# A change to a kernel

A Trainium2 kernel in Tile. Each change is traced through the code before it is run; then its result is given, and at the end why.

## The inputs

From the reference program:

~~~python
kernel_name = 'mk_recurrent_d1_jaxref_r4_6f8e87'
~~~

The reference program's inputs, by name, type and shape:

~~~text
L0_attn_x: float32 [4, 512, 512]
L0_attn_w_qkv: float32 [512, 1536]
L0_attn_w_out: float32 [512, 512]
L0_attn_q_gamma: float32 [32]
L0_attn_k_gamma: float32 [32]
L0_ffn_wq_gate: int32 [1408, 512]
L0_ffn_s_gate: float32 [1408]
L0_ffn_wq_up: int32 [1408, 512]
L0_ffn_s_up: float32 [1408]
L0_ffn_wq_down: int32 [512, 1408]
L0_ffn_s_down: float32 [512]
~~~

## The kernel

This version passes the check below. Parts that the changes do not touch are left out, as marked.

~~~python
from contextlib import ExitStack
import numpy as np
import concourse.bass as bass
import concourse.tile as tile
from concourse import mybir
from concourse.bass import ts
from concourse.masks import make_identity
from concourse._compat import with_exitstack
F32 = mybir.dt.float32
F32R = mybir.dt.float32r
U32 = mybir.dt.uint32
I32 = mybir.dt.int32
AF = mybir.ActivationFunctionType
ALU = mybir.AluOpType
AX = mybir.AxisListType
PSUM = bass.MemoryType.PSUM
P = 128
B, N, D = 4, 512, 512
NH, HD = 16, 32
HID = 1408
NT = N // P
NC = D // P
NF = HID // P
HPG = P // HD
LN_EPS = 1e-5
RMS_EPS = 1e-6
THETA = 10000.0
ZERO_POINT = 128.0
BIG = 1e30
EXACT_MAX = 4096.0
def rope_table():
    exponent = np.arange(0, HD, 2, dtype=np.float32) / np.float32(HD)
    inv_freq = np.float32(1.0) / np.float32(THETA) ** exponent
    freqs = np.arange(N, dtype=np.float32)[:, None] * inv_freq[None, :]
    emb = np.concatenate((freqs, freqs), axis=-1)
    sign = np.where(np.arange(HD) < HD // 2, -1.0, 1.0).astype(np.float32)
    k = np.stack((np.cos(emb), np.sin(emb) * sign), axis=1)
    q = k * np.float32(-1.0 / np.sqrt(HD))
    return np.ascontiguousarray(np.stack((q, k), axis=1).astype(np.float32))
@with_exitstack
def interleaved(
    ctx: ExitStack,
    tc: tile.TileContext,
    x: bass.AP,
    w_qkv: bass.AP,
    w_out: bass.AP,
    q_gamma: bass.AP,
    k_gamma: bass.AP,
    wq_gate: bass.AP,
    s_gate: bass.AP,
    wq_up: bass.AP,
    s_up: bass.AP,
    wq_down: bass.AP,
    s_down: bass.AP,
    rope: bass.AP,
    out: bass.AP,
    wide: bass.AP,
):
    nc = tc.nc
    xf = x.rearrange("b t d -> (b t) d")
# ... lines 61 to 70 stand in the diff
    ps_v = ctx.enter_context(tc.tile_pool(name="ps_v", bufs=1, space=PSUM))
    ps_d = ctx.enter_context(tc.tile_pool(name="ps_d", bufs=1, space=PSUM))
    ctx.enter_context(tc.manual_schedule())
    def work(name):
        return wk.tile([P, N], F32, tag="wk", name=name)
    def bank_a(name):
        return ps_a.tile([P, 512], F32, tag="a", name=name)
    def bank_t(name):
# ... lines 79 to 84 stand in the diff
            xt = xp.tile([P, D], F32, tag="x", name=f"x_{b}_{t}")
            nc.sync.dma_start(xt, xf[ts(b * NT + t, P), :])
# ... lines 87 to 98 stand in the diff
        nc.scalar.dma_start(gam[:, i, 1, half:HD], g[0:half].partition_broadcast(P))
    tab = const.tile([P, NT, 2, 2, HD], F32, name="tab")
    nc.scalar.dma_start(tab, rope.rearrange("(t p) a c d -> p t a c d", p=P))
    srow = work("srow")
    at = 0
    for s in (s_gate, s_up):
        n = s.shape[0] // P
        nc.scalar.dma_start(srow[at : at + n, 0:P], s.rearrange("(c p) -> c p", p=P))
# ... lines 107 to 116 stand in the diff
        out=mask,
        in_=mask,
        compare_op=ALU.is_ge,
        fill=BIG,
        base=N - P,
        pattern=[[-1, N]],
        channel_multiplier=1,
    )
    wout = const.tile([P, NC, D], F32, name="wout")
    wgT = const.tile([P, NC, HID], F32R, name="wgT")
    wuT = const.tile([P, NC, HID], F32R, name="wuT")
    wdT = const.tile([P, NF, D], F32R, name="wdT")
    scales = const.tile([P, 2 * NF], F32, name="scales")
    def prepare_scales():
        tp = bank_t("sps")
        nc.tensor.transpose(tp[:, 0:at], srow[0:at, 0:P], ident[0:at, 0:at])
        nc.vector.tensor_copy(scales, tp[:, 0:at])
    def prepare_table():
        tab_f = tab.rearrange("p t a c d -> p t (a c d)")
        gam_f = gam.rearrange("p a c d -> p (a c d)")
        nc.vector.tensor_tensor(
# ... lines 138 to 193 stand in the diff
        nc.vector.tensor_reduce(row, largest, AX.X, ALU.max)
        tp = bank_t("largest_t")
# ... lines 196 to 208 stand in the diff
            st = small.tile([P, nc.vector.BN_STATS_DIM], F32, tag="st", name=f"st_{b}_{t}")
# ... lines 210 to 225 stand in the diff
        tp3 = tp.rearrange("p (c r) -> p c r", r=P)
# ... lines 227 to 299 stand in the diff
                bank = bank_a(f"sc_{self.id}_{j}")
# ... lines 301 to 308 stand in the diff
                self.banks.append(bank)
# ... lines 310 to 317 stand in the diff
                    in0=self.banks[j][:, : self.keys],
                    in1=mask[:, N - self.keys :],
                    scale=1.0,
                    scalar=3.0e38,
                    op0=ALU.add,
                    op1=ALU.min,
                    accum_out=least,
                )
                nc.scalar.activation(
                    pr,
                    pr,
                    AF.Exp,
                    bias=least,
                    scale=-1.0,
                    accum_out=self.sums[:, self.t, j : j + 1],
                )
                self.probs.append(pr)
        def turn(self, n, scalar):
            tp = bank_t(f"pt_{self.id}_{n}")
            pT = ptp.tile([P, N], F32, tag="pT", name=f"pT_{self.id}_{n}")
            for i in range(self.per):
                for k in range(self.t + 1):
                    nc.tensor.transpose(
                        tp[:, ts(i * (self.t + 1) + k, P)],
                        self.probs[n * self.per + i][:, ts(k, P)],
# ... lines 343 to 365 stand in the diff
                    )
        def spread_sums(self):
            nc.vector.reciprocal(self.sums, self.sums)
            self.spread = work(f"spread_{self.id}")
            nc.gpsimd.tensor_copy(
                heads(self.spread),
                self.sums.rearrange("p t j -> p (t j)")
                .unsqueeze(2)
                .to_broadcast([P, NT * HPG, HD]),
            )
        def divide(self):
            tp = bank_t(f"rt_{self.id}")
            for t in range(NT):
# ... lines 379 to 389 stand in the diff
            bank = bank_a(f"h{i}_{b}_{f}")
            for c in range(NC):
                for a in (xh, xl):
                    nc.tensor.matmul(
                        bank,
                        lhsT=w[:, c, ts(f, P)],
                        rhs=a[:, c, :],
                        start=(c == 0 and a is xh),
                        stop=(c == NC - 1 and a is xl),
# ... lines 399 to 412 stand in the diff
            for a in range(2):
                nc.tensor.matmul(
                    bank,
                    lhsT=h[:, i, a, ts(t, P)],
                    rhs=wdT[:, f, :],
                    start=(i == 0 and a == 0),
                    stop=(f == fs[-1] and a == 1),
                )
        def add():
            at = acc[:, t, :]
            if g == 0:
                nc.vector.tensor_copy(at, bank)
            else:
                nc.vector.tensor_tensor(at, bank, at, ALU.add)
            if g == NC - 1:
                nc.gpsimd.tensor_tensor(at, at, sdown, ALU.mult)
        return add
    def gate_all(b):
        for t in range(NT):
            nc.scalar.activation(acc[:, t, :], acc[:, t, :], AF.Silu)
    def project_out(b, t):
        xr = xp.tile([P, D], F32, tag="x", name=f"xr_{b}_{t}")
        nc.sync.dma_start(xr, xf[ts(b * NT + t, P), :])
        bank = bank_a(f"so_{b}_{t}")
# ... lines 437 to 443 stand in the diff
            )
        o = work(f"o_{b}_{t}")
# ... lines 446 to 575 stand in the diff
    last.divide()
    for t in range(NT):
        project_out(B - 1, t)
@with_exitstack
def in_float32(
    ctx: ExitStack,
    tc: tile.TileContext,
    x: bass.AP,
    w_qkv: bass.AP,
    w_out: bass.AP,
    q_gamma: bass.AP,
    k_gamma: bass.AP,
    wq_gate: bass.AP,
    s_gate: bass.AP,
    wq_up: bass.AP,
    s_up: bass.AP,
    wq_down: bass.AP,
    s_down: bass.AP,
    rope: bass.AP,
    out: bass.AP,
):
    nc = tc.nc
    xf = x.rearrange("b t d -> (b t) d")
    of = out.rearrange("b t d -> (b t) d")
    const = ctx.enter_context(tc.tile_pool(name="const", bufs=1))
    xp = ctx.enter_context(tc.tile_pool(name="xp", bufs=2 * NT))
    xtp = ctx.enter_context(tc.tile_pool(name="xtp", bufs=1))
    seq = ctx.enter_context(tc.tile_pool(name="seq", bufs=4))
    pp = ctx.enter_context(tc.tile_pool(name="pp", bufs=6))
    ptp = ctx.enter_context(tc.tile_pool(name="ptp", bufs=6))
    wk = ctx.enter_context(tc.tile_pool(name="wk", bufs=8))
    small = ctx.enter_context(tc.tile_pool(name="small", bufs=4))
    ps_acc = ctx.enter_context(tc.tile_pool(name="ps_acc", bufs=4, space=PSUM))
    ps_mm = ctx.enter_context(tc.tile_pool(name="ps_mm", bufs=3, space=PSUM))
    ps_pv = ctx.enter_context(tc.tile_pool(name="ps_pv", bufs=1, space=PSUM))
    def work(name, dtype=F32):
        return wk.tile([P, N], dtype, tag="wk", name=name)
# ... lines 613 to 617 left out
    def evacuate(dst, src):
        copies[0] += 1
        if copies[0] % 2:
            nc.vector.tensor_copy(dst, src)
        else:
            nc.scalar.copy(dst, src)
    def load_x(b):
        tiles = []
        for t in range(NT):
            xt = xp.tile([P, D], F32, tag="x", name=f"x_{b}_{t}")
            nc.sync.dma_start(xt, xf[ts(b * NT + t, P), :])
            tiles.append(xt)
        return tiles
    ident = const.tile([P, P], F32, name="ident")
    make_identity(nc, ident)
    x_next = load_x(0)
    wqkv = const.tile([P, NC, 3 * D], F32, name="wqkv")
    for c in range(NC):
        nc.sync.dma_start(wqkv[:, c, :], w_qkv[ts(c, P), :])
    mask = const.tile([P, N], F32, name="mask")
    nc.gpsimd.memset(mask, 0.0)
    nc.gpsimd.affine_select(
# ... lines 640 to 643 left out
        base=N - P,
        pattern=[[-1, N]],
        channel_multiplier=1,
    )
    gam = const.tile([P, 2, 2, HD], F32, name="gam")
    half = HD // 2
    for i, g in enumerate((q_gamma, k_gamma)):
        nc.sync.dma_start(gam[:, i, 0, :], g.partition_broadcast(P))
        nc.sync.dma_start(gam[:, i, 1, 0:half], g[half:HD].partition_broadcast(P))
        nc.sync.dma_start(gam[:, i, 1, half:HD], g[0:half].partition_broadcast(P))
    tab = const.tile([P, NT, 2, 2, HD], F32, name="tab")
    nc.sync.dma_start(tab, rope.rearrange("(t p) a c d -> p t a c d", p=P))
    tab_f = tab.rearrange("p t a c d -> p t (a c d)")
    gam_f = gam.rearrange("p a c d -> p (a c d)")
    nc.vector.tensor_tensor(
        tab_f, tab_f, gam_f.unsqueeze(1).to_broadcast([P, NT, 4 * HD]), ALU.mult
    )
    wout = const.tile([P, NC, D], F32, name="wout")
    nc.sync.dma_start(wout, w_out.rearrange("(c p) m -> p c m", p=P))
    scales = const.tile([P, 2 * NF + NC], F32, name="scales")
    srow = work("srow")
    at = 0
    for s in (s_gate, s_up, s_down):
        n = s.shape[0] // P
# ... lines 668 to 670 left out
    nc.tensor.transpose(sps[:, 0:at], srow[0:at, 0:P], ident[0:at, 0:at])
    nc.vector.tensor_copy(scales, sps[:, 0:at])
    wgT = const.tile([P, NC, HID], F32, name="wgT")
    wuT = const.tile([P, NC, HID], F32, name="wuT")
    wdT = const.tile([P, NF, D], F32, name="wdT")
    def prepare(src, scale, n, dst, name):
        raw = work(f"raw_{name}", I32)
        nc.sync.dma_start(raw[:, : n * P], src)
        wf = work(f"wf_{name}")
        nc.vector.tensor_scalar(
            wf[:, : n * P], raw[:, : n * P], -ZERO_POINT, scale, ALU.add, ALU.mult
        )
        tp = mm_bank(f"wt_{name}")
        for c in range(n):
            nc.tensor.transpose(tp[:, ts(c, P)], wf[:, ts(c, P)], ident)
        tp3 = tp[:, : n * P].rearrange("p (c r) -> p c r", r=P)
        evacuate(dst, tp3)
    def preparations():
        for i, (src, dst) in enumerate(((wq_gate, wgT), (wq_up, wuT))):
            for f in range(NF):
                col = i * NF + f
                yield (src[ts(f, P), :], scales[:, col : col + 1], NC, dst[:, :, ts(f, P)], f"{i}_{f}")
        for m in range(NC):
            for f in range(0, NF, 4):
                n = min(4, NF - f)
                col = 2 * NF + m
                yield (
                    wq_down[ts(m, P), f * P : (f + n) * P],
                    scales[:, col : col + 1],
                    n,
                    wdT[:, f : f + n, ts(m, P)],
                    f"2_{m}_{f}",
                )
    todo = list(preparations())
    def normalise(b, x_tiles):
        xnT = xtp.tile([P, NC, N], F32, tag="xnT", name=f"xnT_{b}")
        mv = small.tile([P, NT, 2], F32, tag="mv", name=f"mv_{b}")
        for t in range(NT):
            st = small.tile([P, nc.vector.BN_STATS_DIM], F32, tag="st", name=f"st_{b}_{t}")
            nc.vector.bn_stats(st, x_tiles[t])
            nc.vector.bn_aggr(mv[:, t, :], st)
        rstd = small.tile([P, NT], F32, tag="ln_rstd", name=f"ln_rstd_{b}")
        nc.vector.tensor_scalar_add(rstd, mv[:, :, 1], LN_EPS)
        nc.scalar.sqrt(rstd, rstd)
        nc.vector.reciprocal(rstd, rstd)
        for t in range(NT):
            xn = work(f"xn_{b}_{t}")
            nc.vector.tensor_scalar(
                xn, x_tiles[t], mv[:, t, 0:1], rstd[:, t : t + 1], ALU.subtract, ALU.mult
            )
            tp = mm_bank(f"xnt_{b}_{t}")
            for c in range(NC):
                nc.tensor.transpose(tp[:, ts(c, P)], xn[:, ts(c, P)], ident)
            tp3 = tp.rearrange("p (c r) -> p c r", r=P)
            evacuate(xnT[:, :, ts(t, P)], tp3)
        return xnT
    def project_qkv(b, xnT):
        qT = seq.tile([P, NC, N], F32, tag="seq", name=f"qT_{b}")
        kT = seq.tile([P, NC, N], F32, tag="seq", name=f"kT_{b}")
        v = seq.tile([P, NT, D], F32, tag="seq", name=f"v_{b}")
        def rotated(t):
            banks = []
            for i in range(3):
                bank = acc_bank(f"qk_{b}_{t}_{i}") if i < 2 else mm_bank(f"v_{b}_{t}")
                for c in range(NC):
                    nc.tensor.matmul(
                        bank,
# ... lines 738 to 744 left out
            ss = small.tile([P, 2, NH], F32, tag="ss", name=f"ss_{b}_{t}")
            for i in range(2):
                sq = work(f"sq_{b}_{t}_{i}")
# ... lines 748 to 754 left out
            res = []
            for i in range(2):
# ... lines 757 to 764 left out
                qc = work(f"qc_{b}_{t}_{i}")
                qc3 = qc.rearrange("p (h d) -> p h d", d=HD)
                cos = tab[:, t, i, 0, :].unsqueeze(1).to_broadcast([P, NH, HD])
                nc.gpsimd.tensor_tensor(qc3, qn3, cos, ALU.mult)
                qs = work(f"qs_{b}_{t}_{i}")
                qs3 = qs.rearrange("p (h d) -> p h d", d=HD)
                for lo, hi in ((0, half), (half, 0)):
                    sin = tab[:, t, i, 1, lo : lo + half].unsqueeze(1)
# ... lines 773 to 781 left out
        def turn(t, pair):
            for i, dst in enumerate((qT, kT)):
                tp = mm_bank(f"qkt_{b}_{t}_{i}")
                for g in range(NC):
                    nc.tensor.transpose(tp[:, ts(g, P)], pair[i][:, ts(g, P)], ident)
                evacuate(dst[:, :, ts(t, P)], tp.rearrange("p (g r) -> p g r", r=P))
        before = None
        for t in range(NT):
            pair = rotated(t)
            if before is not None:
                turn(*before)
            before = (t, pair)
        turn(*before)
        return qT, kT, v
    def attention(b, qT, kT, v, between):
        oT = seq.tile([P, NC, N], F32, tag="seq", name=f"oT_{b}")
        sums, pvs = {}, {}
        def scores(g, t):
            if t == 0:
                sums[g] = small.tile([P, NT, HPG], F32, tag="sums", name=f"sums_{b}_{g}")
            keys = (t + 1) * P
            banks = []
            for j in range(HPG):
                bank = acc_bank(f"sc_{b}_{g}_{t}_{j}")
                rows = slice(j * HD, (j + 1) * HD)
                nc.tensor.matmul(
                    bank[:, :keys],
                    lhsT=qT[rows, g, ts(t, P)],
                    rhs=kT[rows, g, :keys],
                    start=True,
                    stop=True,
                )
                banks.append(bank)
            least = small.tile([P, HPG], F32, tag="least", name=f"least_{b}_{g}_{t}")
            probs = []
            for j in range(HPG):
                pr = pp.tile([P, N], F32, tag="pr", name=f"pr_{b}_{g}_{t}_{j}")
                nc.vector.tensor_tensor_reduce(
                    out=pr[:, :keys],
                    in0=banks[j][:, :keys],
                    in1=mask[:, N - keys :],
                    scale=1.0,
                    scalar=3.0e38,
                    op0=ALU.add,
                    op1=ALU.min,
                    accum_out=least[:, j : j + 1],
                )
                nc.scalar.activation(
                    pr[:, :keys],
                    pr[:, :keys],
                    AF.Exp,
                    bias=least[:, j : j + 1],
                    scale=-1.0,
                    accum_out=sums[g][:, t, j : j + 1],
                )
                probs.append(pr)
            return probs
        def values(g, t, probs):
            if t == 0:
                pvs[g] = ps_pv.tile([P, N], F32, tag="pv", name=f"pv_{b}_{g}")
            keys = (t + 1) * P
            turned = []
            for j in range(HPG):
                tp = mm_bank(f"pt_{b}_{g}_{t}_{j}")
                for k in range(t + 1):
                    nc.tensor.transpose(tp[:, ts(k, P)], probs[j][:, ts(k, P)], ident)
                pT = ptp.tile([P, N], F32, tag="pT", name=f"pT_{b}_{g}_{t}_{j}")
                evacuate(pT[:, :keys], tp[:, :keys])
                turned.append(pT)
            for k in range(t + 1):
                for j in range(HPG):
                    head = g * HPG + j
                    nc.tensor.matmul(
                        pvs[g][j * HD : (j + 1) * HD, ts(t, P)],
                        lhsT=v[:, k, ts(head, HD)],
                        rhs=turned[j][:, ts(k, P)],
                        start=(k == 0),
                        stop=(k == t),
                    )
            if t == NT - 1:
                finish(g)
# ... lines 863 to 875 left out
        before = None
# ... lines 877 to 885 left out
    def project_out(b, oT):
        s = seq.tile([P, NT, D], F32, tag="seq", name=f"s_{b}")
        for t in range(NT):
            bank = mm_bank(f"so_{b}_{t}")
            for g in range(NC):
                nc.tensor.matmul(
                    bank,
                    lhsT=oT[:, g, ts(t, P)],
                    rhs=wout[:, g, :],
                    start=(g == 0),
                    stop=(g == NC - 1),
                )
            evacuate(s[:, t, :], bank)
        return s
    def ffn(b, xnT, s, x_tiles):
        down = [acc_bank(f"dn_{b}_{t}") for t in range(NT)]
# ... lines 902 to 918 left out
        def contract(f, h):
            for t in range(NT):
                nc.tensor.matmul(
                    down[t],
                    lhsT=h[:, ts(t, P)],
                    rhs=wdT[:, f, :],
                    start=(f == 0),
                    stop=(f == NF - 1),
                )
        before = None
# ... lines 929 to 941 left out
        x_tiles = x_next
        xnT = normalise(b, x_tiles)
        qT, kT, v = project_qkv(b, xnT)
# ... lines 945 to 950 left out
        oT = attention(b, qT, kT, v, between)
        s = project_out(b, oT)
        ffn(b, xnT, s, x_tiles)
def attn_times_ffn(tc: tile.TileContext, *args: bass.AP):
    nc = tc.nc
    with tc.tile_pool(name="flag", bufs=1) as flag:
# ... lines 957 to 974 left out
def kernel(**inputs):
# ... lines 976 to 981 left out
    for name, a in given.items():
        arrays[f"in_{name}"] = a
        args.append(
            nc.dram_tensor(f"in_{name}", a.shape, mybir.dt.from_np(a.dtype), kind="ExternalInput").ap()
        )
    args.append(nc.dram_tensor("out_0", (B, N, D), F32, kind="ExternalOutput").ap())
# ... lines 988 to 991 left out
~~~

## The check

Each version is built for the chip and then run in the instruction-level simulator with its race detector on. The run must end, and the outputs must be finite and agree with the reference within bounds. A version can fail by a data race, a semaphore race, a deadlock, NaN or inf, wrong values, a read of memory that it has not written, or a refusal by the build. The simulator fills memory that was never written with NaN and refuses most reads of bytes that still belong to an earlier tile. Tile gives a tile its slot at its first write; tiles of one tag take their slots in the order in which the code first writes them, while other ready work may be reordered; a deadlock over slots is found when the kernel is built.

## Change 1, to the kernel above

~~~diff
--- before.py
+++ after.py
@@ -61,10 +61,13 @@
     of = out.rearrange("b t d -> (b t) d")
     const = ctx.enter_context(tc.tile_pool(name="const", bufs=1))
     seq = ctx.enter_context(tc.tile_pool(name="seq", bufs=1))
-    xp = ctx.enter_context(tc.tile_pool(name="xp", bufs=NT + 1))
+    two = ctx.enter_context(tc.tile_pool(name="two", bufs=2))
+    xp = ctx.enter_context(tc.tile_pool(name="xp", bufs=NT))
     pp = ctx.enter_context(tc.tile_pool(name="pp", bufs=6))
     ptp = ctx.enter_context(tc.tile_pool(name="ptp", bufs=4))
-    wk = ctx.enter_context(tc.tile_pool(name="wk", bufs=5))
+    qp = ctx.enter_context(tc.tile_pool(name="qp", bufs=NT))
+    tp_ = ctx.enter_context(tc.tile_pool(name="tmp", bufs=3))
+    wk = ctx.enter_context(tc.tile_pool(name="wk", bufs=3))
     small = ctx.enter_context(tc.tile_pool(name="small", bufs=4))
     ps_a = ctx.enter_context(tc.tile_pool(name="ps_a", bufs=4, space=PSUM))
     ps_t = ctx.enter_context(tc.tile_pool(name="ps_t", bufs=2, space=PSUM))
@@ -79,6 +82,11 @@
         return ps_t.tile([P, 512], F32, tag="t", name=name)
     def heads(a):
         return a.rearrange("p (h d) -> p h d", d=HD)
+    def copy(scalar, dst, src):
+        if scalar:
+            nc.scalar.copy(dst, src)
+        else:
+            nc.vector.tensor_copy(dst, src)
     def load_x(b):
         tiles = []
         for t in range(NT):
@@ -87,12 +95,13 @@
             tiles.append(xt)
         return tiles
     half = HD // 2
-    chunks = [list(range(3 * g, min(3 * g + 3, NF))) for g in range(NC)]
-    FC = len(chunks[0])
+    first = NF - 3 * (NC - 1)
+    chunks = [list(range(first))] + [list(range(first + 3 * g, first + 3 * g + 3)) for g in range(NC - 1)]
+    FC = 3
     ident = const.tile([P, P], F32, name="ident")
     make_identity(nc, ident)
     x_tiles = [load_x(0)] + [None] * (B - 1)
-    gam = const.tile([P, 2, 2, HD], F32, name="gam")
+    gam = work("gam")[:, 0 : 4 * HD].rearrange("p (a c d) -> p a c d", a=2, c=2)
     for i, g in enumerate((q_gamma, k_gamma)):
         nc.scalar.dma_start(gam[:, i, 0, :], g.partition_broadcast(P))
         nc.scalar.dma_start(gam[:, i, 1, 0:half], g[half:HD].partition_broadcast(P))
@@ -107,10 +116,14 @@
         at += n
     sdown = const.tile([P, D], F32, name="sdown")
     nc.scalar.dma_start(sdown, s_down.partition_broadcast(P))
-    wqkv = const.tile([P, NC, 3 * D], F32, name="wqkv")
-    for i in range(3):
+    wqkv = const.tile([P, NC, 3, NC, P], F32, name="wqkv")
+    def load_wqkv(groups):
         for c in range(NC):
-            nc.sync.dma_start(wqkv[:, c, ts(i, D)], w_qkv[ts(c, P), ts(i, D)])
+            nc.sync.dma_start(
+                wqkv[:, c, :, groups, :],
+                w_qkv[ts(c, P), :].rearrange("p (i g d) -> p i g d", i=3, g=NC)[:, :, groups, :],
+            )
+    load_wqkv(slice(0, 1))
     mask = const.tile([P, N], F32, name="mask")
     nc.gpsimd.memset(mask, 0.0)
     nc.gpsimd.affine_select(
@@ -138,56 +151,60 @@
             tab_f, tab_f, gam_f.unsqueeze(1).to_broadcast([P, NT, 4 * HD]), ALU.mult
         )
     def preparations():
-        for f in range(NF):
-            for name, src, dst in (("g", wq_gate, wgT), ("u", wq_up, wuT)):
-                yield src[ts(f, P), :], NC, dst[:, :, ts(f, P)], f"{name}_{f}"
-        for f in range(0, NF, 4):
-            n = min(4, NF - f)
-            for m in range(NC):
-                yield (
-                    wq_down[ts(m, P), f * P : (f + n) * P],
-                    n,
-                    wdT[:, f : f + n, ts(m, P)],
-                    f"d_{m}_{f}",
-                )
+        down = 0
+        for fs in chunks:
+            for f in fs:
+                for name, src, dst in (("g", wq_gate, wgT), ("u", wq_up, wuT)):
+                    yield src[ts(f, P), :], NC, dst[:, :, ts(f, P)], f"{name}_{f}"
+            while down <= fs[-1]:
+                n = min(4, NF - down)
+                for m in range(NC):
+                    yield (
+                        wq_down[ts(m, P), down * P : (down + n) * P],
+                        n,
+                        wdT[:, down : down + n, ts(m, P)],
+                        f"d_{m}_{down}",
+                    )
+                down += n
     todo = list(preparations())
     n_prep = len(todo)
-    n_down = n_prep - 2 * NF
     largest = const.tile([P, n_prep], F32, name="largest")
     loaded, ready = [], []
-    def load_weights(n, pool, tag):
-        for _ in range(n):
-            if todo:
-                src, k, dst, name = todo.pop(0)
-                raw = pool.tile([P, N], F32, tag=tag, name=f"w_{name}")
-                nc.sync.dma_start(raw[:, : k * P].bitcast(U32), src.bitcast(U32))
-                loaded.append((raw, k, dst, name))
-    def centre_weights(n):
-        for _ in range(n):
-            if loaded:
-                raw, k, dst, name = loaded.pop(0)
-                wf = raw[:, : k * P]
-                nc.gpsimd.tensor_scalar_add(wf, wf.bitcast(U32), -ZERO_POINT)
-                ready.append((wf, k, dst, name))
+    def load_weights():
+        if todo:
+            src, k, dst, name = todo.pop(0)
+            raw = xp.tile([P, N], F32, tag="x", name=f"w_{name}")[:, : k * P]
+            nc.sync.dma_start(raw.bitcast(U32), src.bitcast(U32))
+            loaded.append((raw, k, dst, name))
+    def convert_weights():
+        raw, k, dst, name = loaded.pop(0)
+        nc.scalar.copy(raw, raw.bitcast(U32))
+        ready.append((raw, k, dst, name))
     prepared = [0]
-    def turn_weights(n):
+    def turn_weights():
+        raw, k, dst, name = ready.pop(0)
+        tp = bank_t(f"wt_{name}")
+        for c in range(k):
+            nc.tensor.transpose(tp[:, ts(c, P)], raw[:, ts(c, P)], ident)
+        i = prepared[0]
+        prepared[0] += 1
+        nc.vector.tensor_scalar(
+            dst,
+            tp[:, : k * P].rearrange("p (c r) -> p c r", r=P),
+            -ZERO_POINT,
+            None,
+            ALU.add,
+            ALU.max,
+            accum_out=largest[:, i : i + 1],
+        )
+    def weights(n):
         for _ in range(n):
             if ready:
-                wf, k, dst, name = ready.pop(0)
-                tp = bank_t(f"wt_{name}")
-                for c in range(k):
-                    nc.tensor.transpose(tp[:, ts(c, P)], wf[:, ts(c, P)], ident)
-                i = prepared[0]
-                prepared[0] += 1
-                nc.vector.tensor_scalar(
-                    dst,
-                    tp[:, : k * P].rearrange("p (c r) -> p c r", r=P),
-                    0.0,
-                    None,
-                    ALU.add,
-                    ALU.max,
-                    accum_out=largest[:, i : i + 1],
-                )
+                turn_weights()
+        while loaded and len(ready) < 2:
+            convert_weights()
+        while todo and len(ready) + len(loaded) < NT:
+            load_weights()
     def find_wide():
         assert prepared[0] == n_prep
         row = small.tile([P, 1], F32, tag="row", name="largest_row")
@@ -196,13 +213,14 @@
         nc.tensor.transpose(tp[0:1, 0:P], row, ident)
         nc.vector.tensor_reduce(row[0:1, :], tp[0:1, 0:P], AX.X, ALU.max)
         nc.vector.tensor_single_scalar(wide, row[0:1, :], EXACT_MAX, ALU.is_gt)
-    qT = seq.tile([P, NC, N], F32, name="qT")
-    kT = seq.tile([P, NC, N], F32, name="kT")
-    v = seq.tile([P, NT, D], F32, name="v")
+    qT = seq.tile([P, N], F32, name="qT")
+    kT = seq.tile([P, N], F32, name="kT")
+    oT = seq.tile([P, NC, N], F32, name="oT")
+    xnT = seq.tile([P, NC, N], F32, name="xnT")
     xh = seq.tile([P, NC, N], F32R, name="xh")
     xl = seq.tile([P, NC, N], F32R, name="xl")
     acc = seq.tile([P, NT, D], F32, name="acc")
-    room = ctx.enter_context(tc.tile_pool(name="room", bufs=1))
+    h = seq.tile([P, FC, 2, N], F32R, name="h")
     def ln_stats(b):
         mv = small.tile([P, NT, 2], F32, tag="mv", name=f"mv_{b}")
         for t in range(NT):
@@ -210,16 +228,14 @@
             nc.vector.bn_stats(st, x_tiles[b][t])
             nc.vector.bn_aggr(mv[:, t, :], st)
         rstd = small.tile([P, NT], F32, tag="ln_rstd", name=f"ln_rstd_{b}")
-        nc.vector.tensor_scalar_add(rstd, mv[:, :, 1], LN_EPS)
-        nc.scalar.sqrt(rstd, rstd)
-        nc.vector.reciprocal(rstd, rstd)
+        nc.vector.tensor_scalar(rstd, mv[:, :, 1], LN_EPS, -0.5, ALU.add, ALU.pow)
         return mv, rstd
-    def ln_apply(b, t, mv, rstd):
+    def ln_apply(b, t, mv, rstd, engine):
         xt = x_tiles[b][t]
-        nc.vector.tensor_scalar(
+        engine.tensor_scalar(
             xt, xt, mv[:, t, 0:1], rstd[:, t : t + 1], ALU.subtract, ALU.mult
         )
-    def ln_turn(b, t, xnT):
+    def ln_turn(b, t):
         tp = bank_t(f"xnt_{b}_{t}")
         for c in range(NC):
             nc.tensor.transpose(tp[:, ts(c, P)], x_tiles[b][t][:, ts(c, P)], ident)
@@ -227,73 +243,67 @@
         cols = ts(t, P)
         nc.scalar.copy(xnT[:, :, cols], tp3)
         nc.scalar.copy(xh[:, :, cols], tp3)
-        nc.vector.tensor_tensor(xl[:, :, cols], tp3, xh[:, :, cols].bitcast(F32), ALU.subtract)
-    def project(b, t, xnT, extras):
-        banks = []
-        for i in range(3):
-            bank = bank_a(f"qkv{i}_{b}_{t}")
+        nc.gpsimd.tensor_tensor(
+            xl[:, :, cols], xnT[:, :, cols], xh[:, :, cols].bitcast(F32), ALU.subtract
+        )
+    class Projection:
+        def __init__(self, b, g):
+            self.b, self.g = b, g
+            self.v = two.tile([P, NT, P], F32, tag="v", name=f"v_{b}_{g}")
+            self.banks, self.qk = {}, {}
+        def product(self, t):
+            bank = bank_a(f"qkv_{self.b}_{self.g}_{t}")[:, : 3 * P]
             for c in range(NC):
                 nc.tensor.matmul(
-                    bank,
+                    bank.rearrange("p (i d) -> p i d", i=3),
                     lhsT=xnT[:, c, ts(t, P)],
-                    rhs=wqkv[:, c, ts(i, D)],
+                    rhs=wqkv[:, c, :, self.g, :],
                     start=(c == 0),
                     stop=(c == NC - 1),
                 )
-            banks.append(bank)
-            for e in extras[i]:
-                e()
-        ss = small.tile([P, 2, NH], F32, tag="ss", name=f"ss_{b}_{t}")
-        res = []
-        for i in range(2):
-            sq = work(f"sq_{b}_{t}_{i}")
-            nc.scalar.activation(sq, banks[i], AF.Square)
-            bank3 = heads(banks[i])
-            qc, qs = (
-                pp.tile([P, N], F32, tag="pr", name=f"q{c}_{b}_{t}_{i}") for c in "cs"
+            self.banks[t] = bank
+        def rotate(self, t):
+            bank = self.banks[t]
+            name = f"{self.b}_{self.g}_{t}"
+            sq = tp_.tile([P, 2 * P], F32, tag="tmp", name=f"sq_{name}")
+            nc.scalar.activation(sq, bank[:, : 2 * P], AF.Square)
+            nc.scalar.copy(self.v[:, t, :], bank[:, 2 * P :])
+            qk = qp.tile([P, 2 * P], F32, tag="qk", name=f"qk_{name}")
+            qs = tp_.tile([P, 2 * P], F32, tag="tmp", name=f"qs_{name}")
+            def four(a):
+                return a.rearrange("p (i h d) -> p i h d", i=2, d=HD)
+            def table(k, cols):
+                a = tab[:, t, :, k, cols]
+                return a.unsqueeze(2).to_broadcast([P, 2, HPG, a.shape[-1]])
+            bank4 = four(bank[:, : 2 * P])
+            nc.vector.tensor_tensor(four(qk), bank4, table(0, slice(0, HD)), ALU.mult)
+            for lo, hi in ((0, half), (half, 0)):
+                lo, hi = slice(lo, lo + half), slice(hi, hi + half)
+                nc.vector.tensor_tensor(
+                    four(qs)[:, :, :, lo], bank4[:, :, :, hi], table(1, lo), ALU.mult
+                )
+            ss = small.tile([P, 2 * HPG], F32, tag="ss", name=f"ss_{name}")
+            nc.vector.tensor_reduce(ss, heads(sq), AX.X, ALU.add)
+            nc.vector.tensor_scalar(ss, ss, 1.0 / HD, RMS_EPS, ALU.mult, ALU.add)
+            nc.vector.tensor_single_scalar(ss, ss, -0.5, ALU.pow)
+            nc.gpsimd.tensor_tensor(qk, qk, qs, ALU.add)
+            nc.gpsimd.tensor_tensor(
+                heads(qk), heads(qk), ss.unsqueeze(2).to_broadcast([P, 2 * HPG, HD]), ALU.mult
             )
-            cos = tab[:, t, i, 0, :].unsqueeze(1).to_broadcast([P, NH, HD])
-            nc.vector.tensor_tensor(heads(qc), bank3, cos, ALU.mult)
-            for lo, hi in ((0, half), (half, 0)):
-                sin = tab[:, t, i, 1, lo : lo + half].unsqueeze(1)
-                nc.vector.tensor_tensor(
-                    heads(qs)[:, :, lo : lo + half],
-                    bank3[:, :, hi : hi + half],
-                    sin.to_broadcast([P, NH, half]),
-                    ALU.mult,
-                )
-            nc.vector.tensor_reduce(ss[:, i, :], heads(sq), AX.X, ALU.add)
-            nc.gpsimd.tensor_tensor(qc, qc, qs, ALU.add)
-            res.append(qc)
-        nc.scalar.copy(v[:, t, :], banks[2])
-        nc.vector.tensor_scalar(ss, ss, 1.0 / HD, RMS_EPS, ALU.mult, ALU.add)
-        nc.scalar.sqrt(ss, ss)
-        nc.vector.reciprocal(ss, ss)
-        for i in range(2):
-            nc.gpsimd.tensor_tensor(
-                heads(res[i]),
-                heads(res[i]),
-                ss[:, i, :].unsqueeze(2).to_broadcast([P, NH, HD]),
-                ALU.mult,
-            )
-        return res
-    def turn(b, t, pair):
-        for i, dst in enumerate((qT, kT)):
-            tp = bank_t(f"qkt_{b}_{t}_{i}")
-            for g in range(NC):
-                nc.tensor.transpose(tp[:, ts(g, P)], pair[i][:, ts(g, P)], ident)
-            tp3 = tp.rearrange("p (g r) -> p g r", r=P)
-            if i == 0:
-                nc.scalar.copy(dst[:, :, ts(t, P)], tp3)
-            else:
-                nc.vector.tensor_copy(dst[:, :, ts(t, P)], tp3)
+            self.qk[t] = qk
+        def turn(self):
+            for i, dst in enumerate((qT, kT)):
+                tp = bank_t(f"qkt{i}_{self.b}_{self.g}")
+                for t in range(NT):
+                    nc.tensor.transpose(tp[:, ts(t, P)], self.qk[t][:, ts(i, P)], ident)
+                copy(i == 0, dst, tp)
     class Step:
-        def __init__(self, b, g, t, sums, pv):
-            self.b, self.g, self.t, self.sums, self.pv = b, g, t, sums, pv
+        def __init__(self, b, g, t, v, sums, pv):
+            self.b, self.g, self.t, self.v, self.sums, self.pv = b, g, t, v, sums, pv
             self.keys = (t + 1) * P
             self.id = f"{b}_{g}_{t}"
             self.per = min(HPG, N // self.keys)
-            self.probs, self.turned = [], []
+            self.rooms, self.probs, self.turned = [], [], []
         def scores(self):
             self.banks = []
             for j in range(HPG):
@@ -301,8 +311,8 @@
                 rows = slice(j * HD, (j + 1) * HD)
                 nc.tensor.matmul(
                     bank[:, : self.keys],
-                    lhsT=qT[rows, self.g, ts(self.t, P)],
-                    rhs=kT[rows, self.g, : self.keys],
+                    lhsT=qT[rows, ts(self.t, P)],
+                    rhs=kT[rows, : self.keys],
                     start=True,
                     stop=True,
                 )
@@ -310,8 +320,10 @@
             self.least = small.tile([P, HPG], F32, tag="least", name=f"least_{self.id}")
         def probabilities(self, *js):
             for j in js:
-                pr = pp.tile([P, N], F32, tag="pr", name=f"pr_{self.id}_{j}")
-                pr = pr[:, : self.keys]
+                i = j % self.per
+                if i == 0:
+                    self.rooms.append(pp.tile([P, N], F32, tag="pr", name=f"pr_{self.id}_{j}"))
+                pr = self.rooms[-1][:, i * self.keys : (i + 1) * self.keys]
                 least = self.least[:, j : j + 1]
                 nc.vector.tensor_tensor_reduce(
                     out=pr,
@@ -343,23 +355,14 @@
                         ident,
                     )
             used = self.per * self.keys
-            if scalar:
-                nc.scalar.copy(pT[:, :used], tp[:, :used])
-            else:
-                nc.vector.tensor_copy(pT[:, :used], tp[:, :used])
+            copy(scalar, pT[:, :used], tp[:, :used])
             self.turned += [pT[:, i * self.keys : (i + 1) * self.keys] for i in range(self.per)]
-        def turn_01(self):
-            self.turn(0, scalar=False)
-            self.turn(1, scalar=False)
-        def turn_23(self):
-            self.turn(2, scalar=True)
-            self.turn(3, scalar=False)
         def values(self):
             for k in range(self.t + 1):
                 for j in range(HPG):
                     nc.tensor.matmul(
                         self.pv[j * HD : (j + 1) * HD, ts(self.t, P)],
-                        lhsT=v[:, k, ts(self.g * HPG + j, HD)],
+                        lhsT=self.v[:, k, ts(j, HD)],
                         rhs=self.turned[j][:, ts(k, P)],
                         start=(k == 0),
                         stop=(k == self.t),
@@ -379,11 +382,11 @@
                 nc.tensor.transpose(tp[:, ts(t, P)], self.spread[:, ts(t, P)], ident)
             rT = work(f"rT_{self.id}")
             nc.scalar.copy(rT, tp)
-            nc.vector.tensor_tensor(qT[:, self.g, :], self.pv, rT, ALU.mult)
-    def steps(b, g):
+            nc.vector.tensor_tensor(oT[:, self.g, :], self.pv, rT, ALU.mult)
+    def steps(b, g, v):
         sums = small.tile([P, NT, HPG], F32, tag="sums", name=f"sums_{b}_{g}")
         pv = ps_v.tile([P, N], F32, tag="pv", name=f"pv_{b}_{g}")
-        return [Step(b, g, t, sums, pv) for t in range(NT)]
+        return [Step(b, g, t, v, sums, pv) for t in range(NT)]
     def hidden(b, f):
         banks = []
         for i, w in enumerate((wgT, wuT)):
@@ -399,14 +402,14 @@
                     )
             banks.append(bank)
         return banks
-    def gated(b, f, banks, h):
+    def gated(b, f, banks, to):
         sil = work(f"sil_{b}_{f}")
         gate, up = (scales[:, i * NF + f : i * NF + f + 1] for i in range(2))
         nc.scalar.activation(sil, banks[0], AF.Silu, scale=gate)
         nc.vector.scalar_tensor_tensor(sil, banks[1], up, sil, ALU.mult, ALU.mult)
-        nc.scalar.copy(h[:, 0, :], sil)
-        nc.gpsimd.tensor_tensor(h[:, 1, :], sil, h[:, 0, :].bitcast(F32), ALU.subtract)
-    def contract(b, g, t, h):
+        nc.scalar.copy(to[:, 0, :], sil)
+        nc.gpsimd.tensor_tensor(to[:, 1, :], sil, to[:, 0, :].bitcast(F32), ALU.subtract)
+    def contract(b, g, t):
         bank = ps_d.tile([P, D], F32, tag="dn", name=f"dn_{b}_{g}_{t}")
         fs = chunks[g]
         for i, f in enumerate(fs):
@@ -437,7 +440,7 @@
         for g in range(NC):
             nc.tensor.matmul(
                 bank,
-                lhsT=qT[:, g, ts(t, P)],
+                lhsT=oT[:, g, ts(t, P)],
                 rhs=wout[:, g, :],
                 start=(g == 0),
                 stop=(g == NC - 1),
@@ -446,130 +449,113 @@
         nc.vector.tensor_tensor(o, bank, acc[:, t, :], ALU.mult)
         nc.gpsimd.tensor_tensor(o, o, xr, ALU.add)
         nc.sync.dma_start(of[ts(b * NT + t, P), :], o)
-    def first_projection():
-        xnT = room.tile([P, NC, N], F32, tag="room", name="xnT_0")
-        mv, rstd = ln_stats(0)
-        for t in range(NT):
-            ln_apply(0, t, mv, rstd)
-        ln_turn(0, 0, xnT)
-        prepare_table()
-        load_weights(4, ptp, "pT")
-        def weights():
-            turn_weights(2)
-            centre_weights(2)
-            if len(todo) > n_down:
-                load_weights(2, ptp, "pT")
-        before = None
-        for t in range(NT):
-            extras = [[weights] for _ in range(3)]
-            if t + 1 < NT:
-                extras[0].append(lambda t=t: ln_turn(0, t + 1, xnT))
-            if before is not None:
-                extras[1].append(lambda before=before: turn(0, *before))
-            before = (t, project(0, t, xnT, extras))
-            if t == 0:
-                nc.sync.dma_start(wout, w_out.rearrange("(c p) m -> p c m", p=P))
-        weights()
-        prepare_scales()
-        assert len(todo) == n_down and not ready and not loaded
-        return lambda: turn(0, *before)
-    def later_projection(b, last):
-        xnT = room.tile([P, NC, N], F32, tag="room", name=f"xnT_{b}")
-        ln_turn(b, 0, xnT)
-        pairs = {}
-        def normal(t):
-            return lambda: ln_turn(b, t, xnT)
-        def result(t):
-            return lambda: project_out(b - 1, t)
-        def turned(t):
-            return lambda: turn(b, t, pairs[t])
-        plan = [
-            [[last.turn_01], [last.turn_23], [last.values, last.spread_sums, normal(1)]],
-            [[last.divide, normal(2)], [lambda: gate_all(b - 1), result(0)], [turned(0), result(1)]],
-            [[result(2), normal(3)], [turned(1)], [result(3)]],
-            [[], [turned(2)], []],
-        ]
-        for t in range(NT):
-            pairs[t] = project(b, t, xnT, plan[t])
-        return turned(3)
-    def hidden_window(b, g, fills):
-        h = room.tile([P, FC, 2, N], F32R, tag="room", name=f"hc_{b}_{g}")
-        for i, f in enumerate(chunks[g]):
+    def hidden_window(b, g, last, fresh):
+        fs = chunks[g]
+        for i, f in enumerate(fs):
             banks = hidden(b, f)
-            for e in fills[i]:
-                e()
+            if b == 0:
+                weights(2)
+            if i == 0:
+                if last is not None:
+                    last.turn(0, scalar=False)
+                    last.turn(1, scalar=False)
+                fresh.turn()
+            if i == 1 and last is not None:
+                last.turn(2, scalar=True)
+                last.turn(3, scalar=False)
             gated(b, f, banks, h[:, i])
-        for e in sum(fills[len(chunks[g]) :], []):
+        if last is not None:
+            last.values()
+            last.spread_sums()
+    def attention_window(b, g, s, fresh, late):
+        def project(t):
+            if fresh is not None:
+                if fresh.b != b:
+                    ln_turn(fresh.b, t)
+                fresh.product(t)
+            if b == 0:
+                weights(1)
+        def rotate(t):
+            if fresh is not None:
+                fresh.rotate(t)
+        s[0].scores()
+        for e in late:
             e()
-        return h
-    def attention_window(b, g, h):
-        s = steps(b, g)
-        s[0].scores()
         s[0].probabilities(0, 1, 2, 3)
-        add = contract(b, g, 0, h)
+        add = contract(b, g, 0)
+        s[1].scores()
+        project(0)
         add()
-        s[1].scores()
-        s[1].probabilities(0, 1, 2)
-        add = contract(b, g, 1, h)
+        s[1].probabilities(0, 1, 2, 3)
         s[0].turn(0, scalar=False)
-        s[1].probabilities(3)
+        rotate(0)
+        add = contract(b, g, 1)
+        s[0].values()
         add()
-        s[0].values()
         s[2].scores()
-        s[2].probabilities(0)
-        s[1].turn(0, scalar=False)
-        s[2].probabilities(1)
-        s[1].turn(1, scalar=True)
-        add = contract(b, g, 2, h)
+        project(1)
+        s[2].probabilities(0, 1, 2, 3)
+        s[1].turn(0, scalar=True)
+        s[1].turn(1, scalar=False)
+        rotate(1)
+        add = contract(b, g, 2)
         s[1].values()
-        s[2].probabilities(2, 3)
         add()
         s[3].scores()
+        project(2)
+        s[3].probabilities(0, 1, 2)
         s[2].turn(0, scalar=True)
-        s[3].probabilities(0)
+        s[3].probabilities(3)
         s[2].turn(1, scalar=False)
-        s[3].probabilities(1)
+        add = contract(b, g, 3)
         s[2].turn(2, scalar=True)
-        add = contract(b, g, 3, h)
-        s[3].probabilities(2)
         s[2].turn(3, scalar=False)
+        add()
+        rotate(2)
+        project(3)
         s[2].values()
-        add()
-        s[3].probabilities(3)
-        return s[3]
-    last = None
-    for b in range(B):
-        tail = later_projection(b, last) if b else first_projection()
-        for g in range(NC):
-            if g == 0:
-                fills = [[tail], [], [], []]
-            else:
-                fills = [
-                    [last.turn_01],
-                    [last.turn_23],
-                    [last.values, last.spread_sums],
-                    [last.divide],
-                ]
-            if b == 0 and g < 3:
-                load_weights(4, wk, "wk")
-                def weights():
-                    centre_weights(2)
-                    turn_weights(2)
-                fills[1].append(weights)
-                fills[2].append(weights)
-            h = hidden_window(b, g, fills)
-            if b == 0 and g == 3:
-                find_wide()
-            if g == 1 and b + 1 < B:
-                x_tiles[b + 1] = load_x(b + 1)
-            if g == NC - 1 and b + 1 < B:
-                mv, rstd = ln_stats(b + 1)
-            last = attention_window(b, g, h)
-            if g == NC - 1 and b + 1 < B:
-                for t in range(NT):
-                    ln_apply(b + 1, t, mv, rstd)
-    last.turn_01()
-    last.turn_23()
+        rotate(3)
+    units = [(b, g) for b in range(B) for g in range(NC)]
+    def prologue():
+        mv, rstd = ln_stats(0)
+        for t in range(NT):
+            ln_apply(0, t, mv, rstd, nc.vector)
+        prepare_table()
+        fresh = Projection(0, 0)
+        for t in range(NT):
+            ln_turn(0, t)
+        load_wqkv(slice(1, NC))
+        for t in range(NT):
+            weights(2)
+            fresh.product(t)
+            fresh.rotate(t)
+        prepare_scales()
+        return fresh
+    fresh, last, norm = prologue(), None, None
+    for u, (b, g) in enumerate(units):
+        hidden_window(b, g, last, fresh)
+        if (b, g) == (0, 1):
+            nc.sync.dma_start(wout, w_out.rearrange("(c p) m -> p c m", p=P))
+        if g == NC - 1 and b + 1 < B:
+            x_tiles[b + 1] = load_x(b + 1)
+            mv, rstd = ln_stats(b + 1)
+            for t in range(NT):
+                ln_apply(b + 1, t, mv, rstd, nc.gpsimd)
+        if (b, g) == (0, NC - 1):
+            find_wide()
+        late = []
+        if last is not None:
+            late.append(last.divide)
+        if g == 0 and b:
+            gate_all(b - 1)
+            for t in range(NT):
+                late.append(lambda t=t: project_out(b - 1, t))
+        s = steps(b, g, fresh.v)
+        fresh = Projection(*units[u + 1]) if u + 1 < len(units) else None
+        attention_window(b, g, s, fresh, late)
+        last = s[3]
+    for n in range(HPG):
+        last.turn(n, scalar=n % 2)
     gate_all(B - 1)
     last.values()
     last.spread_sums()
~~~

### Trace

1. The hunks in order.
   - Pools: `xp` 5→4, `wk` 5→3; new `two`, `qp`, `tmp`. Adds the `copy` helper.
   - `chunks` reordered, `FC = 3`; `gam` moves into tag "wk"; `wqkv` laid out by group.
   - Weight preparation goes through `xp` tag "x", with -128 added in the PSUM read.
   - `qT`, `kT` become one group wide; `oT`, `xnT`, `h` are fixed in `seq`; `room` goes.
   - LN uses `ALU.pow`; `xl` is formed on GpSimd from SBUF; `Projection` takes one group, one bank per t.
   - `Step` packs probabilities and reads its own `v`; `divide` writes `oT`.
   - The schedule is rewritten: `hidden_window`, `attention_window` with `late`, `prologue`, final tail.

2. Space. const: 512 + 2048 (tab) + 2048 (sdown) + 24576 (wqkv) + 2048 (mask) + 8192 (wout) + 3·22528 + 96 + 160 = 107264. seq: 2·2048 + 5·8192 + 12288 = 57344. Then two 4096, xp 8192, pp 12288, ptp 8192, qp 4096, tmp 3072, wk 6144, and small 4·256 = 1024. The total is 211712 bytes against about 212,800, so about 1,100 remain, enough for a small flag tile. PSUM: 4+2+1+1 = 8 banks. It fits.

3. Are weights ready when read? n_prep = 22 + 12 = 34. Chunks are [0,1], [2,3,4], [5,6,7], [8,9,10].
   - Prologue calls turn 0, 0, 2, 2: total 4, covering g/u of f=0,1.
   - Window 0 turns 2+2, making 8, which includes the four down pieces for f 0..3 that `contract` needs. Attention adds 4: 12.
   - Window 1: f=2 needs 10, f=4 needs 14 and finds 16; the end is 18, covering down 4..7. Then 22.
   - Window 2 ends at 28, then 32. Window 3's first `weights(2)` gives 34; down 8..10 are items 31–34.
   - `assert prepared[0] == n_prep` holds, and `load_x(1)` comes with all four "x" slots free of weights.

4. Operand legality. `xl` on GpSimd reads `xnT` and `xh`, both SBUF. `nc.scalar.copy(raw, raw.bitcast(U32))` is in place, element by element. The QKV product has 384 output columns in one 2 KiB bank. GpSimd in `rotate` touches only `qk`, `qs`, `ss`. `oT[:, g, :]` is written by `divide` before `project_out` reads it, and wqkv groups 1..3 are loaded before the first attention window. All close.

5. Other rings. `gam` and `srow` take two of three "wk" slots and are read by `prepare_table` and `prepare_scales` before any `sil`. `v` has two slots: window u writes u+1's, while u-1's last reader, `last.values()`, ran in hidden window u. pp: s[1] 2 rooms plus s[2] 4 rooms = 6. s[3]'s first two take s[1]'s, and its third waits on `s[2].turn(0)`, a PE transpose that needs nothing from that Vector instruction. Its fourth waits likewise on `s[2].turn(1)`. No cycle here.

6. Ring "a": four slots. Can `product` follow four score banks? In the window, `s[1].scores()` takes four, then `project(0)` asks for a fifth before `s[1].probabilities(0, 1, 2, 3)`. PE waits until Vector has read sc_1's first bank. Vector's earlier work there is `add()`, which depends on `contract`, issued earlier on PE. Vector reaches the reduction with its scores already computed, the slot frees, and PE goes on. The same holds for project(1) after s[2] and project(2) after s[3]. That suspicion closes with per-engine order.

7. Now `late`, same ring. The lines are `s[0].scores()`, `for e in late: e()`, `s[0].probabilities(0, 1, 2, 3)`. For b=0, `late` holds at most `last.divide`. That uses `bank_t`, one ACT copy, and a Vector multiply of `self.pv`, and needs no "a" slot. Windows (0,1) to (0,3) proceed.

8. Window (1,0): `if g == 0 and b` appends four `project_out(b - 1, t)` to `late`. HPG = 4, so `s[0].scores()` fills all four "a" slots with sc_1_0_0_0..3. Hidden banks and qkv banks have been consumed. Next is `last.divide`, then `project_out(0, 0)`: `bank = bank_a(f"so_{b}_{t}")`, a fifth live tile. Its first matmul needs a score bank released.

9. Who releases it? The only readers of the score banks are `in0=self.banks[j][:, : self.keys]` in `probabilities`, on Vector. In code order these come after `nc.vector.tensor_tensor(o, bank, acc[:, t, :], ALU.mult)` of `project_out(0, 0)`. The Vector multiply waits for the so_0_0 matmul; the matmul waits for the slot; the slot waits for the Vector reduction behind the multiply. The Trainium skill (PSUM page) states that the VectorE queue is strict FIFO, so hardware cannot step the reduction past the waiting multiply.

10. Could scheduling put the reduction first? The kernel enters `tc.manual_schedule()`, whose name and the carefully interleaved calls indicate that each engine keeps the written order. If ready work were moved, `tensor_tensor_reduce` is ready once scores finish, and the cycle would dissolve. Step 6 differs: its slot is released by Vector work with no dependence on the waiting matmul. The old `later_projection` placed `result(0)` with only two qkv banks live, so it never had this shape.

11. Remaining places: pv has one bank, and `divide` in `late` precedes `s[0].values()`. x_1 tiles are released by `ln_turn` in window (0,3) before `xr` loads. The tail's `project_out` runs after all probabilities. These hold.

12. Weighing: space is tight but fits, and data is written before it is read. The slot cycle at (1,0) is met on every schedule that keeps Vector's written order, and it would be found when the kernel is built. The expected failure is a deadlock over the four "a" banks; the remaining doubt is whether the reduction can be reordered.

Verdict before the run: it deadlocks (chance of passing: 13 in 100).

### Result

The version deadlocked.

~~~text
DeadlockException: Deadlock detected!
Tile w_g_4_477 (needed by I-478, InstDMACopy from kernel.py::177) is waiting for a slot of tag 'x' of pool 'xp' (bufs=4); all of that tag's slots are held by w_g_2_368, w_g_3_421, w_u_2_370, w_u_3_423.
Tile qkv_0_1_0_465 (needed by I-466, InstMatmult from kernel.py::257) is waiting for a slot of tag 'a' of pool 'ps_a' (bufs=4); all of that tag's slots are held by sc_0_0_1_0_456, sc_0_0_1_1_458, sc_0_0_1_2_460, sc_0_0_1_3_462.
If the tiles on a line above must be live at the same time, raise bufs= for their tag or give some of them another tag.
  line 974, in kernel: with tile.TileContext(nc) as tc:
~~~

## Trying a fix

Window (0,0) stops at `project(0)`. `s[1].scores()` fills all four "a" slots with sc_0_0_1_0..3, so the first matmul of qkv_0_1_0 waits for a Vector reduction in `s[1].probabilities`. After `fresh.product(t)` the change emits `weights(1)`: the w_g_2 transposes queue on PE behind that matmul, and their Vector `tensor_scalar` stands before the reductions. This closes the cycle that step 6 dismissed; w_g_4 merely waits for w_g_2's "x" slot. The weight turn must precede the product, as it needs no "a" bank; `project` serves every t. Steps 8 and 9 describe the same slip, not yet reached: `late` runs `project_out` behind four score banks, so `late` must come before `s[0].scores()`. More "a" banks are impossible: PSUM has all 8 in use.

~~~diff
--- before.py
+++ after.py
@@ -470,16 +470,16 @@
     def attention_window(b, g, s, fresh, late):
         def project(t):
+            if b == 0:
+                weights(1)
             if fresh is not None:
                 if fresh.b != b:
                     ln_turn(fresh.b, t)
                 fresh.product(t)
-            if b == 0:
-                weights(1)
         def rotate(t):
             if fresh is not None:
                 fresh.rotate(t)
-        s[0].scores()
         for e in late:
             e()
+        s[0].scores()
         s[0].probabilities(0, 1, 2, 3)
         add = contract(b, g, 0)
~~~

The w_g_2 transposes now need only a "t" bank, so Vector passes their evacuation, reaches the score reductions and frees an "a" slot for the product. In `late`, the hidden banks are already consumed, and each so_ bank is released by its own multiply before scores ask for slots. Weight counts before each use stay the same. The remaining risk is a fault in the rewritten schedule or arithmetic that the build had not reached; the rings recounted here close. Chance of passing: 82 in 100.

The patched version was refused by the build.

~~~text
DOES NOT COMPILE: (TensorScalarPtr: I-168)Source Kernel "kernel:"File "kernel.py",line 231 [INTERNAL_ERROR] [NCC_IXCG864] ISA check failed
 6# 0x000055F38903159B in bin/walrus_driver
[cut]
~~~

### A second try, on top of the first

The first try's fault is gone: scheduling reports no deadlock, and the compiler back end now refuses an instruction that the stop had hidden. The message, cut after its stack, names TensorScalarPtr I-168 at line 231 with NCC_IXCG864. Counting from the diff's header, new line 228 is `nc.vector.bn_stats`, so line 231 is `nc.vector.tensor_scalar(rstd, mv[:, :, 1], LN_EPS, -0.5, ALU.add, ALU.pow)`. The passing kernel read the same operand with the same add and wrote the same tile; only the second operation, `ALU.pow`, is new. Whether the pair or `ALU.pow` alone is refused, the message does not tell. `rotate` also uses `ALU.pow`, and comes later. Both therefore need an inverse square root without it: the square root on ScalarE and reciprocal on VectorE that the passing kernel used.

~~~diff
--- before.py
+++ after.py
@@ -229,5 +229,7 @@
             nc.vector.bn_aggr(mv[:, t, :], st)
         rstd = small.tile([P, NT], F32, tag="ln_rstd", name=f"ln_rstd_{b}")
-        nc.vector.tensor_scalar(rstd, mv[:, :, 1], LN_EPS, -0.5, ALU.add, ALU.pow)
+        nc.vector.tensor_scalar_add(rstd, mv[:, :, 1], LN_EPS)
+        nc.scalar.sqrt(rstd, rstd)
+        nc.vector.reciprocal(rstd, rstd)
         return mv, rstd
     def ln_apply(b, t, mv, rstd, engine):
@@ -286,5 +288,6 @@
             nc.vector.tensor_reduce(ss, heads(sq), AX.X, ALU.add)
             nc.vector.tensor_scalar(ss, ss, 1.0 / HD, RMS_EPS, ALU.mult, ALU.add)
-            nc.vector.tensor_single_scalar(ss, ss, -0.5, ALU.pow)
+            nc.scalar.sqrt(ss, ss)
+            nc.vector.reciprocal(ss, ss)
             nc.gpsimd.tensor_tensor(qk, qk, qs, ALU.add)
             nc.gpsimd.tensor_tensor(
~~~

Both replacements are instruction forms that the passing kernel already built, in place on small tiles, so no space is added. Each new `nc.scalar.sqrt` waits only for Vector work written before it, and none stands between a waiting `product` and the reductions that free its bank, so no slot cycle arises. The risk left is another refused form, such as `ln_apply` on GpSimd with [P, 1] scalars, or a wrong value in parts not yet run. Chance of passing: 80 in 100.

The patched version passed the check.

The run confirms the patched version as a whole; it was not run on a chip. The order within `project`, the move of `late` and the two `ALU.pow` replacements were not each tested alone, so whether `rotate` needed its own is unproven. The patch cures the fault, and gives up both `ALU.pow` forms and the start of `s[0].scores()` on PE ahead of `late`, which holds at most `last.divide` in windows without `project_out`. No further place needs mending.

## Why change 1 failed

The deciding rule comes from the code and the messages: under `manual_schedule()` each engine appears to keep the written order, and a slot is freed only after its readers. A request for a bank of a full ring is then safe only if, for at least one of its slots, neither those readers nor any instruction ahead of them, on their engine, depends on the waiting work or on work queued behind it. The weight turn in `project` broke this.

Before the change, `attention_window` asked for no "a" bank beyond its scores and held no weight turn, and projections and `project_out` ran in windows of their own, without score banks. Giving `project` a product and then a weight turn, between `scores` and `probabilities`, closed the cycle; the patched version keeps both there, with the weight turn first.

The runs showed a second, independent fault, which the deadlock hid: the compiler back end must accept the instruction that each operation becomes. It refused the fused add and `ALU.pow` of `ln_stats`. The square root and reciprocal that the kernel used before were accepted.

On a chip. The build stops while the instructions are being ordered, so no program exists and nothing reaches a chip.

The trace in hindsight. The outcome was reached by a wrong cause: steps 8 and 9 built it on `project_out` in window (1,0).
- Step 6, which decided it, is false: "Vector's earlier work there is `add()`". With b = 0 the `tensor_scalar` of `weights(1)` also stands there. "The same holds for project(1)" and project(2) fails alike.
- Step 7, "Windows (0,1) to (0,3) proceed", is false: (0,0) blocks.
- Step 10, "its slot is released by Vector work with no dependence on the waiting matmul", is false for b = 0, by the same `tensor_scalar`.
- Step 12 names "The slot cycle at (1,0)"; the one reported is in (0,0).
- Step 4, "All close", took no account of `ALU.pow`, which stands in step 1 and in the line that the build refused.

The cycle of steps 8 and 9 is a further fault by the code, which no run reached. The patched version lacks it, since `late` precedes `s[0].scores()`. Step 10's reading of `manual_schedule()` was a guess from the name and the interleaved calls; the deadlock message supports it.

To carry over. When a request for a bank is moved between the writes of a full ring and the reads that free it, list every instruction on the reading engine in between, including those of helpers such as `weights(1)`, and check whether any of them, or the reads themselves, depends on the blocked work or on work queued behind it.
